# A change to a kernel

A Trainium2 kernel in raw Bass. Each change is traced through the code before it is run; then its result is given, and at the end why.

## The inputs

From the reference program:

~~~python
kernel_name = 'mk_flamingo_gated_d1_seqx_r8_9343a5'
~~~

The reference program's inputs, by name, type and shape:

~~~text
x: float32 [8, 128, 512]
ctx_4096: float32 [8, 128, 512]
mask_BxSxS2_ff1: float32 [8, 128, 128]
g_xattn: float32 [1]
g_ffn: float32 [1]
L0_xattn_wq: float32 [512, 4096]
L0_xattn_wk: float32 [512, 1024]
L0_xattn_wv: float32 [512, 1024]
L0_xattn_wo: float32 [4096, 512]
L0_ffn_W_gate: float32 [1376, 512]
L0_ffn_W_up: float32 [1376, 512]
L0_ffn_W_down: float32 [512, 1376]
~~~

## The kernel

This version passes the check below.

~~~python
from contextlib import ExitStack
import concourse.bass as bass
from concourse import mybir
P = 128
F32 = mybir.dt.float32
F32R = mybir.dt.float32r
ALU = mybir.AluOpType
ACT = mybir.ActivationFunctionType
AX_X = mybir.AxisListType.X
LN_EPS = 1e-5
MASKED = -1e9
NO_BOUND = 3e38
WARM = 8
RING = 8
def gated_cross_attention_block(
    nc: bass.Bass,
    x: bass.AP,
    ctx_t: bass.AP,
    mask: bass.AP,
    gates: bass.AP,
    wq: bass.AP,
    wk: bass.AP,
    wv: bass.AP,
    wo: bass.AP,
    w_ffn: bass.AP,
    rope: bass.AP,
    ident: bass.AP,
    out: bass.AP,
):
    B, S, DM = x.shape
    KC = DM // P
    G = wk.shape[0]
    HPG = wo.shape[1]
    FC = w_ffn.shape[0]
    HALF = B // 2
    ROWS = HALF * S
    UNITS = G * B
    PAIRS = G // 2
    STEPS = 2 * FC
    assert S == P and ROWS == 512 and DM == 512 and HPG == 4 and B == 8 and G == 8
    rope_order = [(0, 0, 0), (0, 1, 0)]
    rope_order += [(0, half, 1 + h) for half in range(2) for h in range(HPG)]
    rope_order += [(g, half, j) for g in range(1, G) for half in range(2) for j in range(1 + HPG)]
    rope_no = {unit: n for n, unit in enumerate(rope_order)}
    def rope_units(g, b):
        if g + 1 == G:
            return []
        half, h = b // HALF, b % HALF
        units = [(g + 1, half, 0)] if h == 0 else []
        return units + [(g + 1, half, 1 + h)]
    def late_weights(g, b):
        if b == 0 and g + 1 < G:
            return [("q", g + 1, 3)]
        if b in (1, 2) and g % 2 == 0 and g // 2 + 1 < PAIRS:
            return [("v", g // 2 + 1, b - 1)]
        if b >= 5 and g + 2 < G:
            return ([("k", g + 2, 0)] if b == 5 else []) + [("q", g + 2, b - 5)]
        if 1 <= b <= 5 and g == G - 1:
            return [[("gate", 0, 0), ("up", 0, 0), ("gate", 1, 0), ("up", 1, 0), ("down", 0, 0)][b - 1]]
        return []
    def step_weights(t):
        blocks = [("down", t + 1, 0)] if t + 1 < STEPS else []
        return blocks + ([("gate", t + 2, 0), ("up", t + 2, 0)] if t + 2 < STEPS else [])
    blocks = [("v", 0, 0), ("v", 0, 1), ("k", 0, 0)] + [("q", 0, h) for h in range(HPG)]
    blocks += [("o", 0, h) for h in range(HPG)] + [("k", 1, 0)] + [("q", 1, h) for h in range(3)]
    for g in range(G):
        if g >= 1:
            blocks += [("o", g, h) for h in range(HPG)]
        for b in range(B):
            blocks += late_weights(g, b)
    for t in range(STEPS):
        blocks += step_weights(t)
    block_no = {blk: n for n, blk in enumerate(blocks)}
    assert len(block_no) == len(blocks)
    dve_blocks = [("v", 0, 0), ("v", 0, 1), ("k", 0, 0)] + [("o", g, h) for g in (0, G - 1) for h in range(HPG)]
    pool_blocks = [blk for blk in blocks if blk not in dve_blocks]
    with ExitStack() as ctx:
        def sb(name, shape, dt=F32):
            return ctx.enter_context(nc.sbuf_tensor(name, shape, dt))
        def sem(name):
            return ctx.enter_context(nc.semaphore(name))
        xn_hi = sb("xn_hi", [P, 2, KC, ROWS], F32R)
        xn_lo = sb("xn_lo", [P, 2, KC, ROWS], F32R)
        c_hi = sb("c_hi", [P, 2, KC, ROWS], F32R)
        c_lo = sb("c_lo", [P, 2, KC, ROWS], F32R)
        wq_hi = sb("wq_hi", [P, HPG, KC * P], F32R)
        wq_lo = sb("wq_lo", [P, HPG, KC * P], F32R)
        wk_hi = sb("wk_hi", [P, KC * P], F32R)
        wk_lo = sb("wk_lo", [P, KC * P], F32R)
        wv_hi = sb("wv_hi", [P, KC, 2 * P], F32R)
        wv_lo = sb("wv_lo", [P, KC, 2 * P], F32R)
        wo_hi = sb("wo_hi", [P, HPG, DM], F32R)
        wo_lo = sb("wo_lo", [P, HPG, DM], F32R)
        v_hi = sb("v_hi", [P, B, 2 * P], F32R)
        v_lo = sb("v_lo", [P, B, 2 * P], F32R)
        pt_hi = sb("pt_hi", [P, HPG * P], F32R)
        pt_lo = sb("pt_lo", [P, HPG * P], F32R)
        ot_hi = sb("ot_hi", [P, 2, HPG * P], F32R)
        ot_lo = sb("ot_lo", [P, 2, HPG * P], F32R)
        acc = sb("acc", [P, B, DM])
        raw = sb("raw", [P, RING, DM])
        q_rot = sb("q_rot", [P, 2, HPG, ROWS])
        k_rot = sb("k_rot", [P, 2, ROWS])
        bound = sb("bound", [P, B, S])
        tables = sb("tables", [P, 4, P])
        cos_q, sin_q, cos_k, sin_k = (tables[:, n, :] for n in range(4))
        idn = sb("idn", [P, P])
        swap = sb("swap", [P, 2, ROWS])
        rope_c = sb("rope_c", [P, 2, ROWS])
        rope_s = sb("rope_s", [P, 2, ROWS])
        prob = sb("prob", [P, 3, HPG, P])
        nmax = sb("nmax", [P, 2, HPG])
        rsum = sb("rsum", [P, 2, HPG])
        rinv = sb("rinv", [P, 2, HPG])
        stats = sb("stats", [P, B, 6])
        meanvar = sb("meanvar", [P, B, 2])
        vareps = sb("vareps", [P, B])
        rstd = sb("rstd", [P, B])
        minus_mean = sb("minus_mean", [P, B])
        shift = sb("shift", [P, B])
        minus_half = sb("minus_half", [P, B])
        gate_in = sb("gate_in", [P, 2])
        gate_tanh = sb("gate_tanh", [P, 2])
        rows_first = prob[:, 0:2, :, :].rearrange("p n h k -> p n (h k)")
        rows_last = q_rot[:, 0, 0:2, :]
        bank = [ctx.enter_context(nc.psum_tensor(f"bank{n}", [P, 512], F32)) for n in range(8)]
        ps_rope = [bank[0], bank[1]]
        ps_v_first = [bank[2], bank[7], bank[5], bank[6]]
        ps_v = bank[2]
        ps_s = [bank[3], bank[7]]
        ps_pt, ps_o, ps_wo = bank[4], bank[5], bank[6]
        ps_x_first = [bank[4], bank[3]]
        ps_x_last = [bank[0], bank[1], bank[0], bank[1], bank[3], bank[4], bank[7], bank[2]]
        ps_gate = [bank[0], bank[1]]
        ps_up = [bank[2], bank[7]]
        ps_y = [bank[5], bank[6], bank[3], bank[4]]
        FW = 3 * DM
        flat_hi = c_hi[:, :, :, :].rearrange("p a k r -> p (a k r)")
        flat_lo = c_lo[:, :, :, :].rearrange("p a k r -> p (a k r)")
        fw_hi = [flat_hi[:, n * FW:(n + 1) * FW] for n in range(2)]
        fw_lo = [flat_lo[:, n * FW:(n + 1) * FW] for n in range(2)]
        silu = [rope_c[:, n, :] for n in range(2)]
        hid = [prob[:, n, :, :].rearrange("p h k -> p (h k)") for n in range(2)]
        hid_hi = [ot_hi[:, n, :] for n in range(2)]
        hid_lo = [ot_lo[:, n, :] for n in range(2)]
        ident_in, tables_in, mask_in, gates_in = sem("ident_in"), sem("tables_in"), sem("mask_in"), sem("gates_in")
        x_in = [sem(f"x_in{b}") for b in range(B)]
        c_in = [sem(f"c_in{b}") for b in range(B)]
        w_in = [sem(f"w_in{n}") for n in range(RING)]
        out_stored = sem("out_stored")
        w_hi_ok, w_lo_ok, w_lo_dve_ok = sem("w_hi_ok"), sem("w_lo_ok"), sem("w_lo_dve_ok")
        c_hi_ok, c_lo_ok, c_lo_dve_ok = sem("c_hi_ok"), sem("c_lo_ok"), sem("c_lo_dve_ok")
        ln_stats, ln_aggr, ln_var, ln_rstd, ln_shift, ln_rows = (
            sem(n) for n in ("ln_stats", "ln_aggr", "ln_var", "ln_rstd", "ln_shift", "ln_rows"))
        half_ok = sem("half_ok")
        xt_done, xn_hi_ok, xn_lo_ok = sem("xt_done"), sem("xn_hi_ok"), sem("xn_lo_ok")
        bound_cmp, bound_ok, tanh_ok = sem("bound_cmp"), sem("bound_ok"), sem("tanh_ok")
        rope_done, swap_ok, cos_ok, sin_ok, rot_ok = (
            sem(n) for n in ("rope_done", "swap_ok", "cos_ok", "sin_ok", "rot_ok"))
        v_done, v_hi_ok, v_lo_ok = sem("v_done"), sem("v_hi_ok"), sem("v_lo_ok")
        s_done, s_bound_ok, s_max_ok, exp_ok, rinv_ok, prob_ok = (
            sem(n) for n in ("s_done", "s_bound_ok", "s_max_ok", "exp_ok", "rinv_ok", "prob_ok"))
        pt_done, pt_hi_ok, pt_lo_ok = sem("pt_done"), sem("pt_hi_ok"), sem("pt_lo_ok")
        o_done, ot_hi_ok, ot_lo_ok = sem("o_done"), sem("ot_hi_ok"), sem("ot_lo_ok")
        wo_done, acc_ok = sem("wo_done"), sem("acc_ok")
        gate_done, up_done, dn_done = sem("gate_done"), sem("up_done"), sem("dn_done")
        silu_ok, hid_ok, hid_hi_ok, hid_lo_ok, y_done, y_ok = (
            sem(n) for n in ("silu_ok", "hid_ok", "hid_hi_ok", "hid_lo_ok", "y_done", "y_ok"))
        C_DVE = (0, 2, 5)
        C_POOL = tuple(b for b in range(B) if b not in C_DVE)
        def f32(ap):
            return ap.bitcast(F32)
        def part(t, b):
            return t[:, b // HALF, :, (b % HALF) * P:(b % HALF + 1) * P]
        def c_raw(b):
            return q_rot[:, b // HALF, b % HALF, :]
        def chunks(ap):
            return ap.rearrange("p (k r) -> p k r", k=KC)
        def heads(ap):
            return ap.rearrange("p (h r) -> p h r", h=HPG)
        def over_heads(ap):
            return ap.unsqueeze(1).broadcast_to([P, HPG, P])
        def rotated(unit):
            g, half, j = unit
            return k_rot[:, half, :] if j == 0 else q_rot[:, half, j - 1, :]
        def v_cols(g):
            return slice((g % 2) * P, (g % 2 + 1) * P)
        def weight(blk, hi):
            kind, n, m = blk
            if kind == "q":
                return (wq_hi if hi else wq_lo)[:, m, :]
            if kind == "k":
                return (wk_hi if hi else wk_lo)[:, :]
            if kind == "v":
                return (wv_hi if hi else wv_lo)[:, 2 * m:2 * m + 2, :].rearrange("p k r -> p (k r)")
            if kind == "o":
                return (wo_hi if hi else wo_lo)[:, m, :]
            at = ("gate", "up", "down").index(kind) * DM
            return (fw_hi if hi else fw_lo)[n % 2][:, at:at + DM]
        def weight_split(blk):
            if blk in dve_blocks:
                return w_lo_dve_ok, dve_blocks.index(blk) + 1
            return w_lo_ok, pool_blocks.index(blk) + 1
        block = ctx.enter_context(nc.Block())
        @block.sync
        def _(sp):
            def load_c(b):
                sp.dma_start(c_raw(b), ctx_t[b].rearrange("p k r -> p (k r)")).then_inc(c_in[b], 16)
            def load_x(b):
                sp.dma_start(acc[:, b, :], x[b]).then_inc(x_in[b], 16)
            def load_w(blk):
                n = block_no[blk]
                kind, i, m = blk
                if n >= RING:
                    sp.wait_ge(*weight_split(blocks[n - RING]))
                if kind == "q":
                    of = wq[i, m]
                elif kind == "k":
                    of = wk[i]
                elif kind == "v":
                    of = wv[i, m]
                elif kind == "o":
                    of = wo[i, m]
                else:
                    of = w_ffn[i % FC, ("gate", "up", "down").index(kind)]
                sp.dma_start(raw[:, n % RING, :], of).then_inc(w_in[n % RING], 16)
            def store(b):
                sp.wait_ge(y_ok, b + 1)
                sp.dma_start(out[b], acc[:, b, :]).then_inc(out_stored, 16)
            sp.dma_start(idn[:, :], ident).then_inc(ident_in, 16)
            load_c(0)
            load_w(("v", 0, 0))
            load_w(("v", 0, 1))
            for b in range(1, HALF):
                load_c(b)
            load_w(("k", 0, 0))
            for b in range(HALF):
                load_x(b)
            for b in range(HALF, B):
                load_c(b)
            sp.dma_start(tables[:, :, :], rope.rearrange("n p r -> p n r")).then_inc(tables_in, 16)
            for h in range(HPG):
                load_w(("q", 0, h))
            for b in range(HALF, B):
                load_x(b)
            sp.dma_start(bound[:, :, :], mask).then_inc(mask_in, 16)
            sp.dma_start(gate_in[:, :], gates).then_inc(gates_in, 16)
            for h in range(HPG):
                load_w(("o", 0, h))
            load_w(("k", 1, 0))
            for h in range(3):
                load_w(("q", 1, h))
            for g in range(G):
                if g >= 1:
                    for h in range(HPG):
                        load_w(("o", g, h))
                for b in range(B):
                    for blk in late_weights(g, b):
                        load_w(blk)
            for t in range(STEPS):
                for blk in step_weights(t):
                    load_w(blk)
                if t == FC + 1:
                    for b in range(HALF):
                        store(b)
            for b in range(HALF, B):
                store(b)
            sp.wait_ge(out_stored, 16 * B)
        @block.tensor
        def _(pe):
            def product(out_ps, lhs, rhs, first=True, last=True):
                (lh, ll), (rh, rl) = lhs, rhs
                pe.matmul(out_ps, lh, rh, start=first, stop=False)
                pe.matmul(out_ps, lh, rl, start=False, stop=False)
                return pe.matmul(out_ps, ll, rh, start=False, stop=last)
            def weights_ready(blk):
                pe.wait_ge(*weight_split(blk))
            def context_ready(b):
                if b in C_DVE:
                    pe.wait_ge(c_lo_dve_ok, C_DVE.index(b) + 1)
                else:
                    pe.wait_ge(c_lo_ok, C_POOL.index(b) + 1)
            def keep_clock(products):
                for _ in range(products):
                    pe.matmul(bank[3][:, 0:P], idn[:, :], idn[:, :], start=True, stop=True)
            def transpose_x(b, rows, ps):
                for k in range(KC):
                    mm = pe.transpose(ps[:, k * P:(k + 1) * P], rows[:, b % 2, k * P:(k + 1) * P], idn[:, :])
                mm.then_inc(xt_done, 1)
            def first_transpose_x(b):
                pe.wait_ge(ln_rows, b + 1)
                if b >= 2:
                    pe.wait_ge(xn_lo_ok, b - 1)
                transpose_x(b, rows_first, ps_x_first[b % 2])
            def last_transpose_x(b):
                pe.wait_ge(ln_rows, B + b + 1)
                if b in (2, 3):
                    pe.wait_ge(xn_lo_ok, B + b - 1)
                elif b in (6, 7):
                    pe.wait_ge(hid_ok, b - 4)
                transpose_x(b, rows_last, ps_x_last[b])
            def project_v(pair, b):
                n = pair * B + b
                if pair == 0:
                    context_ready(b)
                    weights_ready(("v", 0, 1))
                    if b >= 4:
                        pe.wait_ge(v_lo_ok, b - 3)
                    ps = ps_v_first[b % 4]
                else:
                    weights_ready(("v", pair, 1))
                    pe.wait_ge(v_lo_ok, n)
                    ps = ps_v
                for k in range(KC):
                    mm = product(ps[:, 0:2 * P], (part(c_hi, b)[:, k, :], part(c_lo, b)[:, k, :]),
                                 (wv_hi[:, k, :], wv_lo[:, k, :]), k == 0, k == KC - 1)
                mm.then_inc(v_done, 1)
            def project_rope(unit):
                g, half, j = unit
                n = rope_no[unit]
                if n >= 2:
                    pe.wait_ge(cos_ok, n - 1)
                if j == 0:
                    weights_ready(("k", g, 0))
                    w, act = (wk_hi[:, :], wk_lo[:, :]), (c_hi, c_lo)
                else:
                    weights_ready(("q", g, j - 1))
                    w, act = (wq_hi[:, j - 1, :], wq_lo[:, j - 1, :]), (xn_hi, xn_lo)
                for k in range(KC):
                    c = slice(k * P, (k + 1) * P)
                    mm = product(ps_rope[n % 2][:, :], (w[0][:, c], w[1][:, c]),
                                 (act[0][:, half, k, :], act[1][:, half, k, :]), k == 0, k == KC - 1)
                mm.then_inc(rope_done, 1)
            def scores(u):
                g, b = u // B, u % B
                half, r = b // HALF, slice((b % HALF) * P, (b % HALF + 1) * P)
                pe.wait_ge(rot_ok, rope_no[(g, half, HPG)] + 1)
                if u >= 2:
                    pe.wait_ge(exp_ok, u - 1)
                for h in range(HPG):
                    mm = pe.matmul(ps_s[u % 2][:, h * P:(h + 1) * P], q_rot[:, half, h, r], k_rot[:, half, r],
                                   start=True, stop=True)
                mm.then_inc(s_done, 1)
            def spread_probs(u):
                pe.wait_ge(prob_ok, u + 1)
                if u >= 1:
                    pe.wait_ge(pt_lo_ok, u)
                for h in range(HPG):
                    mm = pe.transpose(ps_pt[:, h * P:(h + 1) * P], prob[:, u % 3, h, :], idn[:, :])
                mm.then_inc(pt_done, 1)
            def weigh_values(u):
                g, b = u // B, u % B
                pe.wait_ge(pt_lo_ok, u + 1)
                pe.wait_ge(v_lo_ok, g // 2 * B + b + 1)
                if u >= 1:
                    pe.wait_ge(ot_lo_ok, u)
                product(ps_o[:, :], (v_hi[:, b, v_cols(g)], v_lo[:, b, v_cols(g)]),
                        (pt_hi[:, :], pt_lo[:, :])).then_inc(o_done, 1)
            def project_out(u):
                pe.wait_ge(ot_lo_ok, u + 1)
                if u >= 1:
                    pe.wait_ge(acc_ok, u)
                for h in range(HPG):
                    weights_ready(("o", u // B, h))
                    c = slice(h * P, (h + 1) * P)
                    product(ps_wo[:, :], (ot_hi[:, u % 2, c], ot_lo[:, u % 2, c]), (wo_hi[:, h, :], wo_lo[:, h, :]),
                            h == 0, h == HPG - 1).then_inc(wo_done, 1)
            def gate_or_up(t, kind, ps, done):
                weights_ready((kind, t, 0))
                half, at = t // FC, ("gate", "up").index(kind) * DM
                for k in range(KC):
                    c = slice(at + k * P, at + (k + 1) * P)
                    mm = product(ps[:, :], (fw_hi[t % 2][:, c], fw_lo[t % 2][:, c]),
                                 (xn_hi[:, half, k, :], xn_lo[:, half, k, :]), k == 0, k == KC - 1)
                mm.then_inc(done, 1)
            def gate(t):
                if t == 0 or t == FC:
                    pe.wait_ge(xn_lo_ok, B + HALF * (t // FC + 1))
                if t >= 2:
                    pe.wait_ge(silu_ok, t - 1)
                gate_or_up(t, "gate", ps_gate[t % 2], gate_done)
            def up(t):
                if t in (3, 4):
                    pe.wait_ge(xn_lo_ok, B + t + 4)
                elif t >= 2:
                    pe.wait_ge(hid_ok, t - 1)
                gate_or_up(t, "up", ps_up[t % 2], up_done)
            def down(t):
                first, last = t % FC == 0, t % FC == FC - 1
                pe.wait_ge(hid_lo_ok, t + 1)
                weights_ready(("down", t, 0))
                if t == FC:
                    pe.wait_ge(y_ok, HALF)
                for r in range(HALF):
                    if t == 0 and r == 1:
                        pe.wait_ge(acc_ok, UNITS)
                    if t == 0 and r >= 2:
                        pe.wait_ge(xn_lo_ok, B + r + 3)
                    c = slice(r * P, (r + 1) * P)
                    mm = product(ps_y[r][:, :], (hid_hi[t % 2][:, c], hid_lo[t % 2][:, c]),
                                 (fw_hi[t % 2][:, 2 * DM:], fw_lo[t % 2][:, 2 * DM:]), first, last)
                    if last:
                        mm.then_inc(y_done, 1)
                    elif r == HALF - 1:
                        mm.then_inc(dn_done, 1)
            pe.wait_ge(ident_in, 16)
            keep_clock(WARM)
            for b in range(4):
                project_v(0, b)
            project_rope((0, 0, 0))
            project_v(0, 4)
            project_v(0, 5)
            first_transpose_x(0)
            first_transpose_x(1)
            project_v(0, 6)
            project_v(0, 7)
            first_transpose_x(2)
            first_transpose_x(3)
            project_rope((0, 1, 0))
            pe.wait_ge(xn_lo_ok, HALF)
            project_rope((0, 0, 1))
            first_transpose_x(4)
            first_transpose_x(5)
            project_rope((0, 0, 2))
            first_transpose_x(6)
            first_transpose_x(7)
            project_rope((0, 0, 3))
            project_rope((0, 0, 4))
            pe.wait_ge(xn_lo_ok, B)
            project_rope((0, 1, 1))
            project_rope((0, 1, 2))
            pe.wait_ge(bound_ok, 1)
            scores(0)
            scores(1)
            project_rope((0, 1, 3))
            project_rope((0, 1, 4))
            scores(2)
            spread_probs(0)
            scores(3)
            for g in range(G):
                for b in range(B):
                    u = g * B + b
                    units = rope_units(g, b)
                    if u == 0:
                        project_rope(units[0])
                        weigh_values(0)
                        spread_probs(1)
                        project_rope(units[1])
                        continue
                    weigh_values(u)
                    if u + 1 < UNITS:
                        spread_probs(u + 1)
                    project_out(u - 1)
                    if u + 3 < UNITS:
                        scores(u + 3)
                    if g % 2 == 1 and g // 2 + 1 < PAIRS:
                        project_v(g // 2 + 1, b)
                    for unit in units:
                        project_rope(unit)
                    if g == G - 1 and 2 <= b <= 5:
                        last_transpose_x(b - 2)
                    if g == G - 1 and b == 6:
                        gate(0)
                    if g == G - 1 and b == 7:
                        up(0)
            project_out(UNITS - 1)
            gate(1)
            last_transpose_x(4)
            up(1)
            last_transpose_x(5)
            down(0)
            for t in range(1, STEPS):
                if t + 1 < STEPS:
                    gate(t + 1)
                    up(t + 1)
                if t <= 2:
                    last_transpose_x(t + 5)
                down(t)
        @block.scalar
        def _(act):
            def split_c(b):
                act.wait_ge(c_in[b], 16)
                act.activation(part(c_hi, b), chunks(c_raw(b)), ACT.Copy).then_inc(c_hi_ok, 1)
            def split_w(blk):
                n = block_no[blk]
                kind, i, m = blk
                act.wait_ge(w_in[n % RING], 16 * (n // RING + 1))
                if kind == "v" and i >= 1:
                    act.wait_ge(v_done, i * B)
                elif kind == "k" and i >= 1:
                    act.wait_ge(rope_done, rope_no[(i - 1, 1, 0)] + 1)
                elif kind == "q" and i >= 1:
                    act.wait_ge(rope_done, rope_no[(i - 1, 1, 1 + m)] + 1)
                elif kind == "o" and i >= 1:
                    act.wait_ge(wo_done, (i * B - 1) * HPG + m + 1)
                elif kind in ("gate", "up", "down") and i < 2:
                    act.wait_ge(rope_done, rope_no[(G - 1, 1, 0)] + 1)
                elif kind == "gate":
                    act.wait_ge(gate_done, i - 1)
                elif kind == "up":
                    act.wait_ge(up_done, i - 1)
                elif kind == "down":
                    if i - 2 == FC - 1:
                        act.wait_ge(y_done, HALF)
                    else:
                        act.wait_ge(dn_done, i - 1 if i - 2 < FC - 1 else i - 2)
                act.activation(weight(blk, True), raw[:, n % RING, :], ACT.Copy).then_inc(w_hi_ok, 1)
            def take_xn(b, total, ps):
                act.wait_ge(xt_done, total + 1)
                act.activation(part(xn_hi, b), chunks(ps[:, :]), ACT.Copy).then_inc(xn_hi_ok, 1)
            def first_row(b):
                act.wait_ge(ln_shift, b // HALF + 1)
                if b >= 2:
                    act.wait_ge(xt_done, b - 1)
                act.activation(rows_first[:, b % 2, :], acc[:, b, :], ACT.Identity,
                               bias=shift[:, b:b + 1], scale=rstd[:, b:b + 1]).then_inc(ln_rows, 1)
            def last_row(b):
                act.wait_ge(ln_shift, 2 + b + 1)
                if b >= 2:
                    act.wait_ge(xt_done, B + b - 1)
                act.activation(rows_last[:, b % 2, :], acc[:, b, :], ACT.Identity,
                               bias=shift[:, b:b + 1], scale=rstd[:, b:b + 1]).then_inc(ln_rows, 1)
            def first_xn(b):
                take_xn(b, b, ps_x_first[b % 2])
            def last_xn(b):
                take_xn(b, B + b, ps_x_last[b])
            def swap_halves(unit):
                n = rope_no[unit]
                ps = ps_rope[n % 2]
                act.wait_ge(rope_done, n + 1)
                if n >= 2:
                    act.wait_ge(sin_ok, n - 1)
                act.activation(swap[0:P // 2, n % 2, :], ps[P // 2:P, :], ACT.Copy)
                act.activation(swap[P // 2:P, n % 2, :], ps[0:P // 2, :], ACT.Copy).then_inc(swap_ok, 1)
            def take_v(pair, b):
                n = pair * B + b
                ps = ps_v_first[b % 4] if pair == 0 else ps_v
                act.wait_ge(v_done, n + 1)
                act.activation(v_hi[:, b, :], ps[:, 0:2 * P], ACT.Copy).then_inc(v_hi_ok, 1)
            def exponentials(u):
                act.wait_ge(s_max_ok, u + 1)
                for h in range(HPG):
                    e = act.activation(prob[:, u % 3, h, :], ps_s[u % 2][:, h * P:(h + 1) * P], ACT.Exp,
                                       bias=nmax[:, u % 2, h:h + 1], scale=-1.0, accum_out=rsum[:, u % 2, h:h + 1])
                e.then_inc(exp_ok, 1)
            def take_probs(u):
                act.wait_ge(pt_done, u + 1)
                act.activation(pt_hi[:, :], ps_pt[:, :], ACT.Copy).then_inc(pt_hi_ok, 1)
            def take_outputs(u):
                act.wait_ge(o_done, u + 1)
                act.activation(ot_hi[:, u % 2, :], ps_o[:, :], ACT.Copy).then_inc(ot_hi_ok, 1)
            split_c(0)
            split_w(("v", 0, 0))
            split_w(("v", 0, 1))
            split_c(1)
            split_c(2)
            split_c(3)
            split_w(("k", 0, 0))
            take_v(0, 0)
            take_v(0, 1)
            split_c(4)
            take_v(0, 2)
            split_c(5)
            take_v(0, 3)
            split_c(6)
            split_c(7)
            first_row(0)
            first_row(1)
            swap_halves((0, 0, 0))
            split_w(("q", 0, 0))
            take_v(0, 4)
            take_v(0, 5)
            first_xn(0)
            first_xn(1)
            first_row(2)
            first_row(3)
            split_w(("q", 0, 1))
            take_v(0, 6)
            take_v(0, 7)
            first_xn(2)
            first_xn(3)
            first_row(4)
            first_row(5)
            swap_halves((0, 1, 0))
            split_w(("q", 0, 2))
            split_w(("q", 0, 3))
            first_xn(4)
            first_xn(5)
            first_row(6)
            first_row(7)
            swap_halves((0, 0, 1))
            act.wait_ge(gates_in, 16)
            act.activation(gate_tanh[:, :], gate_in[:, :], ACT.Tanh).then_inc(tanh_ok, 1)
            first_xn(6)
            first_xn(7)
            swap_halves((0, 0, 2))
            act.wait_ge(bound_cmp, 1)
            act.activation(bound[:, :, :], bound[:, :, :], ACT.Copy, scale=-NO_BOUND, bias=-MASKED).then_inc(bound_ok, 1)
            swap_halves((0, 0, 3))
            split_w(("o", 0, 0))
            split_w(("o", 0, 1))
            swap_halves((0, 0, 4))
            split_w(("o", 0, 2))
            swap_halves((0, 1, 1))
            split_w(("o", 0, 3))
            exponentials(0)
            swap_halves((0, 1, 2))
            exponentials(1)
            split_w(("k", 1, 0))
            swap_halves((0, 1, 3))
            split_w(("q", 1, 0))
            take_probs(0)
            exponentials(2)
            swap_halves((0, 1, 4))
            exponentials(3)
            for g in range(G):
                for b in range(B):
                    u = g * B + b
                    units = rope_units(g, b)
                    if u == 0:
                        swap_halves(units[0])
                        take_outputs(0)
                        take_probs(1)
                        split_w(("q", 1, 1))
                        split_w(("q", 1, 2))
                        swap_halves(units[1])
                    else:
                        take_outputs(u)
                        if u + 1 < UNITS:
                            take_probs(u + 1)
                        if b == 0:
                            for h in range(HPG):
                                split_w(("o", g, h))
                        if g % 2 == 1 and g // 2 + 1 < PAIRS:
                            take_v(g // 2 + 1, b)
                        if g == G - 1 and 2 <= b <= 5:
                            last_row(b - 2)
                        if u + 3 < UNITS:
                            exponentials(u + 3)
                        for unit in units:
                            swap_halves(unit)
                    for blk in late_weights(g, b):
                        split_w(blk)
                    if g == G - 1 and 2 <= b <= 5:
                        last_xn(b - 2)
            for t in range(STEPS):
                if t == 0:
                    last_row(4)
                    last_row(5)
                act.wait_ge(gate_done, t + 1)
                act.activation(silu[t % 2], ps_gate[t % 2][:, :], ACT.Silu).then_inc(silu_ok, 1)
                if t + 1 < STEPS:
                    split_w(("down", t + 1, 0))
                act.wait_ge(hid_ok, t + 1)
                act.activation(hid_hi[t % 2][:, :], hid[t % 2], ACT.Copy).then_inc(hid_hi_ok, 1)
                if t == 0:
                    last_xn(4)
                    last_xn(5)
                    last_row(6)
                    last_row(7)
                if t in (1, 2):
                    last_xn(t + 5)
                if t + 2 < STEPS:
                    split_w(("gate", t + 2, 0))
                    split_w(("up", t + 2, 0))
        @block.vector
        def _(dve):
            def sub(out_lo, whole, hi):
                return dve.tensor_tensor(out_lo, whole, f32(hi), ALU.subtract)
            def split_c(b):
                dve.wait_ge(c_hi_ok, b + 1)
                sub(part(c_lo, b), chunks(c_raw(b)), part(c_hi, b)).then_inc(c_lo_dve_ok, 1)
            def split_w(blk):
                n = block_no[blk]
                dve.wait_ge(w_hi_ok, n + 1)
                sub(weight(blk, False), raw[:, n % RING, :], weight(blk, True)).then_inc(w_lo_dve_ok, 1)
            def ln_stat(b, total):
                if total < B:
                    dve.wait_ge(x_in[b], 16)
                else:
                    dve.wait_ge(acc_ok, UNITS - B + b + 1)
                dve.bn_stats(stats[:, b, :], acc[:, b, :]).then_inc(ln_stats, 1)
            def ln_moments(b, total):
                dve.wait_ge(ln_stats, total + 1)
                dve.bn_aggr(meanvar[:, b, :], stats[:, b, :]).then_inc(ln_aggr, 1)
            def ln_add_eps(b0, b1, aggregated):
                dve.wait_ge(ln_aggr, aggregated)
                dve.tensor_scalar(minus_mean[:, b0:b1], meanvar[:, b0:b1, 0], -1.0, None, ALU.mult)
                dve.tensor_scalar(vareps[:, b0:b1], meanvar[:, b0:b1, 1], LN_EPS, None, ALU.add).then_inc(ln_var, 1)
            def ln_last(b):
                ln_stat(b, B + b)
                ln_moments(b, B + b)
                ln_add_eps(b, b + 1, B + b + 1)
            def split_xn(b, total, ps):
                dve.wait_ge(xn_hi_ok, total + 1)
                sub(part(xn_lo, b), chunks(ps[:, :]), part(xn_hi, b)).then_inc(xn_lo_ok, 1)
            def first_xn(b):
                split_xn(b, b, ps_x_first[b % 2])
            def last_xn(b):
                split_xn(b, B + b, ps_x_last[b])
            def rope_cos(unit):
                n = rope_no[unit]
                dve.wait_ge(swap_ok, n + 1)
                if n >= 2:
                    dve.wait_ge(rot_ok, n - 1)
                dve.tensor_tensor(heads(rope_c[:, n % 2, :]), heads(ps_rope[n % 2][:, :]),
                                  over_heads(cos_k if unit[2] == 0 else cos_q), ALU.mult).then_inc(cos_ok, 1)
            def rope_sin(unit):
                n = rope_no[unit]
                dve.tensor_tensor(heads(rope_s[:, n % 2, :]), heads(swap[:, n % 2, :]),
                                  over_heads(sin_k if unit[2] == 0 else sin_q), ALU.mult).then_inc(sin_ok, 1)
            def rotate(unit):
                rope_cos(unit)
                rope_sin(unit)
            def split_v(pair, b):
                n = pair * B + b
                ps = ps_v_first[b % 4] if pair == 0 else ps_v
                dve.wait_ge(v_hi_ok, n + 1)
                sub(v_lo[:, b, :], ps[:, 0:2 * P], v_hi[:, b, :]).then_inc(v_lo_ok, 1)
            def row_max(u):
                ps = ps_s[u % 2]
                dve.wait_ge(s_done, u + 1)
                dve.tensor_tensor(heads(ps[:, :]), heads(ps[:, :]), over_heads(bound[:, u % B, :]),
                                  ALU.max).then_inc(s_bound_ok, 1)
                dve.wait_ge(s_bound_ok, u + 1)
                dve.tensor_reduce(nmax[:, u % 2, :], heads(ps[:, :]), AX_X, ALU.min).then_inc(s_max_ok, 1)
            def invert_sums(u):
                dve.wait_ge(exp_ok, u + 1)
                dve.reciprocal(rinv[:, u % 2, :], rsum[:, u % 2, :]).then_inc(rinv_ok, 1)
            def split_probs(u):
                dve.wait_ge(pt_hi_ok, u + 1)
                sub(pt_lo[:, :], ps_pt[:, :], pt_hi[:, :]).then_inc(pt_lo_ok, 1)
            def split_outputs(u):
                dve.wait_ge(ot_hi_ok, u + 1)
                sub(ot_lo[:, u % 2, :], ps_o[:, :], ot_hi[:, u % 2, :]).then_inc(ot_lo_ok, 1)
            def add_out(u):
                dve.wait_ge(wo_done, HPG * (u + 1))
                b = u % B
                dve.scalar_tensor_tensor(out=acc[:, b, :], in0=ps_wo[:, :], scalar=gate_tanh[:, 0:1],
                                         in1=acc[:, b, :], op0=ALU.mult, op1=ALU.add).then_inc(acc_ok, 1)
            split_c(0)
            split_w(("v", 0, 0))
            split_w(("v", 0, 1))
            split_c(2)
            split_w(("k", 0, 0))
            split_v(0, 0)
            ln_stat(0, 0)
            split_v(0, 1)
            ln_stat(1, 1)
            ln_stat(2, 2)
            split_v(0, 2)
            ln_stat(3, 3)
            for b in range(HALF):
                ln_moments(b, b)
            ln_add_eps(0, HALF, HALF)
            split_c(5)
            split_v(0, 3)
            dve.wait_ge(tables_in, 16)
            rotate((0, 0, 0))
            split_v(0, 4)
            split_v(0, 5)
            first_xn(0)
            first_xn(1)
            for b in range(HALF, B):
                ln_stat(b, b)
            for b in range(HALF, B):
                ln_moments(b, b)
            ln_add_eps(HALF, B, B)
            split_v(0, 6)
            split_v(0, 7)
            first_xn(2)
            first_xn(3)
            rotate((0, 1, 0))
            first_xn(4)
            first_xn(5)
            rotate((0, 0, 1))
            first_xn(6)
            first_xn(7)
            rotate((0, 0, 2))
            dve.wait_ge(mask_in, 16)
            dve.tensor_scalar(bound[:, :, :], bound[:, :, :], 0.0, None, ALU.not_equal).then_inc(bound_cmp, 1)
            rotate((0, 0, 3))
            split_w(("o", 0, 0))
            split_w(("o", 0, 1))
            rotate((0, 0, 4))
            split_w(("o", 0, 2))
            dve.wait_ge(bound_ok, 1)
            dve.wait_ge(tanh_ok, 1)
            rotate((0, 1, 1))
            split_w(("o", 0, 3))
            row_max(0)
            row_max(1)
            rope_cos((0, 1, 2))
            invert_sums(0)
            rope_sin((0, 1, 2))
            invert_sums(1)
            rotate((0, 1, 3))
            split_probs(0)
            row_max(2)
            rotate((0, 1, 4))
            invert_sums(2)
            row_max(3)
            for g in range(G):
                for b in range(B):
                    u = g * B + b
                    units = rope_units(g, b)
                    if u == 0:
                        rotate(units[0])
                        invert_sums(3)
                        split_outputs(0)
                        split_probs(1)
                        rotate(units[1])
                        continue
                    split_outputs(u)
                    if u + 1 < UNITS:
                        split_probs(u + 1)
                    add_out(u - 1)
                    if g == G - 1 and b == 0:
                        for h in range(HPG):
                            split_w(("o", g, h))
                    if g % 2 == 1 and g // 2 + 1 < PAIRS:
                        split_v(g // 2 + 1, b)
                    if u + 3 < UNITS:
                        row_max(u + 3)
                    if units:
                        rope_cos(units[0])
                    if g == G - 1 and 1 <= b <= HALF:
                        ln_last(b - 1)
                    if u + 3 < UNITS:
                        invert_sums(u + 3)
                    if units:
                        rope_sin(units[0])
                    for unit in units[1:]:
                        rotate(unit)
                    if g == G - 1 and 2 <= b <= 5:
                        last_xn(b - 2)
                    if g == G - 1 and b > HALF:
                        ln_last(b - 1)
            add_out(UNITS - 1)
            ln_last(B - 1)
            for t in range(STEPS):
                dve.wait_ge(silu_ok, t + 1)
                dve.wait_ge(up_done, t + 1)
                dve.tensor_tensor(hid[t % 2], ps_up[t % 2][:, :], silu[t % 2], ALU.mult).then_inc(hid_ok, 1)
                dve.wait_ge(hid_hi_ok, t + 1)
                sub(hid_lo[t % 2][:, :], hid[t % 2], hid_hi[t % 2][:, :]).then_inc(hid_lo_ok, 1)
                if t == 0:
                    last_xn(4)
                    last_xn(5)
                if t in (1, 2):
                    last_xn(t + 5)
                if t % FC == FC - 1:
                    for r in range(HALF):
                        b = t // FC * HALF + r
                        dve.wait_ge(y_done, b + 1)
                        dve.scalar_tensor_tensor(out=acc[:, b, :], in0=ps_y[r][:, :], scalar=gate_tanh[:, 1:2],
                                                 in1=acc[:, b, :], op0=ALU.mult, op1=ALU.add).then_inc(y_ok, 1)
        @block.gpsimd
        def _(pool):
            def sub(out_lo, whole, hi):
                return pool.tensor_tensor(out_lo, whole, f32(hi), ALU.subtract)
            def split_c(b):
                pool.wait_ge(c_hi_ok, b + 1)
                sub(part(c_lo, b), chunks(c_raw(b)), part(c_hi, b)).then_inc(c_lo_ok, 1)
            def split_w(blk):
                n = block_no[blk]
                pool.wait_ge(w_hi_ok, n + 1)
                sub(weight(blk, False), raw[:, n % RING, :], weight(blk, True)).then_inc(w_lo_ok, 1)
            def ln_scale(b0, b1, count):
                pool.wait_ge(ln_var, count)
                pool.tensor_tensor(rstd[:, b0:b1], vareps[:, b0:b1], minus_half[:, b0:b1],
                                   ALU.pow).then_inc(ln_rstd, 1)
                pool.wait_ge(ln_rstd, count)
                pool.tensor_tensor(shift[:, b0:b1], minus_mean[:, b0:b1], rstd[:, b0:b1],
                                   ALU.mult).then_inc(ln_shift, 1)
            def ln_last(b):
                ln_scale(b, b + 1, 2 + b + 1)
            def rotate(unit):
                n = rope_no[unit]
                pool.wait_ge(cos_ok, n + 1)
                pool.wait_ge(sin_ok, n + 1)
                pool.tensor_tensor(rotated(unit), rope_c[:, n % 2, :], rope_s[:, n % 2, :], ALU.add).then_inc(rot_ok, 1)
            def normalise(u):
                pool.wait_ge(rinv_ok, u + 1)
                p4 = prob[:, u % 3, :, :]
                pool.tensor_tensor(p4, p4, rinv[:, u % 2, :].unsqueeze(2).broadcast_to([P, HPG, P]),
                                   ALU.mult).then_inc(prob_ok, 1)
            pool.memset(minus_half[:, :], -0.5).then_inc(half_ok, 1)
            pool.wait_ge(half_ok, 1)
            split_c(1)
            split_c(3)
            split_c(4)
            ln_scale(0, HALF, 1)
            split_c(6)
            split_c(7)
            rotate((0, 0, 0))
            split_w(("q", 0, 0))
            split_w(("q", 0, 1))
            ln_scale(HALF, B, 2)
            rotate((0, 1, 0))
            split_w(("q", 0, 2))
            split_w(("q", 0, 3))
            for h in range(HPG):
                rotate((0, 0, 1 + h))
            rotate((0, 1, 1))
            normalise(0)
            rotate((0, 1, 2))
            normalise(1)
            split_w(("k", 1, 0))
            rotate((0, 1, 3))
            split_w(("q", 1, 0))
            normalise(2)
            rotate((0, 1, 4))
            normalise(3)
            for g in range(G):
                for b in range(B):
                    u = g * B + b
                    units = rope_units(g, b)
                    if u == 0:
                        rotate(units[0])
                        split_w(("q", 1, 1))
                        split_w(("q", 1, 2))
                        units = units[1:]
                    elif b == 0 and g + 1 < G:
                        for h in range(HPG):
                            split_w(("o", g, h))
                    if 4 <= u + 3 < UNITS:
                        normalise(u + 3)
                    for unit in units:
                        rotate(unit)
                    for blk in late_weights(g, b):
                        split_w(blk)
                    if g == G - 1 and b >= 1:
                        ln_last(b - 1)
            ln_last(B - 1)
            for t in range(STEPS):
                for blk in step_weights(t):
                    split_w(blk)
def rope_tables(n_rows, dim, np):
    inv_freq = 1.0 / np.float32(10000.0) ** (np.arange(0, dim, 2, dtype=np.float32) / np.float32(dim))
    ang = np.arange(n_rows, dtype=np.float32)[:, None] * inv_freq[None, :].astype(np.float32)
    cos, sin = np.cos(ang), np.sin(ang)
    cos = np.concatenate([cos, cos], axis=1)
    sin = np.concatenate([-sin, sin], axis=1)
    by = -1.0 / np.sqrt(np.float64(dim))
    return np.stack([cos.T * by, sin.T * by, cos.T, sin.T]).astype(np.float32)
def kernel(x, ctx_4096, mask_BxSxS2_ff1, g_xattn, g_ffn, L0_xattn_wq, L0_xattn_wk, L0_xattn_wv, L0_xattn_wo,
           L0_ffn_W_gate, L0_ffn_W_up, L0_ffn_W_down):
    import numpy as np
    import concourse.bacc as bacc
    from concourse.bass_utils import run_bass_kernel_spmd
    x, c, mask, g_x, g_f, wq, wk, wv, wo, w_gate, w_up, w_down = (
        np.asarray(a) for a in (x, ctx_4096, mask_BxSxS2_ff1, g_xattn, g_ffn, L0_xattn_wq, L0_xattn_wk,
                                L0_xattn_wv, L0_xattn_wo, L0_ffn_W_gate, L0_ffn_W_up, L0_ffn_W_down))
    B, S, DM = x.shape
    KC, G = DM // P, wk.shape[1] // P
    HPG = wq.shape[1] // (G * P)
    F = w_gate.shape[0]
    FC = -(-F // P)
    pad = FC * P - F
    def kcols(w, heads):
        return w.reshape(KC, P, G, heads, P).transpose(2, 3, 1, 0, 4).reshape(G, heads, P, KC * P)
    def chunked(w):
        return np.pad(w, ((0, pad), (0, 0))).reshape(FC, P, KC, P).transpose(0, 3, 2, 1).reshape(FC, P, KC * P)
    wv_pairs = wv.reshape(2, KC // 2, P, G // 2, 2 * P).transpose(3, 0, 2, 1, 4).reshape(G // 2, 2, P, KC * P)
    down = np.pad(w_down.T, ((0, pad), (0, 0))).reshape(FC, P, DM)
    gates = np.empty((P, 2), x.dtype)
    gates[:, 0], gates[:, 1] = g_x[0], g_f[0]
    arrays = {
        "x": x,
        "ctx_t": c.reshape(B, S, KC, P).transpose(0, 3, 2, 1),
        "mask": mask.transpose(1, 0, 2),
        "gates": gates,
        "wq": kcols(wq, HPG),
        "wk": kcols(wk, 1)[:, 0],
        "wv": wv_pairs,
        "wo": wo.reshape(G, HPG, P, DM),
        "w_ffn": np.stack([chunked(w_gate), chunked(w_up), down], axis=1),
        "rope": rope_tables(S, P, np),
        "ident": np.eye(P, dtype=np.float32),
    }
    arrays = {f"in_{n}": np.ascontiguousarray(a) for n, a in arrays.items()}
    nc = bacc.Bacc("TRN2", target_bir_lowering=False, num_devices=1, dynamic_dma_scratch_size=1024)
    ins = [nc.dram_tensor(n, a.shape, mybir.dt.from_np(a.dtype), kind="ExternalInput").ap() for n, a in arrays.items()]
    out = nc.dram_tensor("out_0", (B, S, DM), F32, kind="ExternalOutput").ap()
    gated_cross_attention_block(nc, *ins, out)
    r = run_bass_kernel_spmd(nc, [arrays], core_ids=[0])
    return r.results[0]["out_0"]
~~~

## The check

Each version is built for the chip and then run in the instruction-level simulator with its race detector on. The run must end, and the outputs must be finite and agree with the reference within bounds. A version can fail by a data race, a semaphore race, a deadlock, NaN or inf, wrong values, a read of memory that it has not written, or a refusal by the build. The simulator fills memory that was never written with NaN and refuses most reads of bytes that still belong to an earlier tile. The race detector takes semaphore waits and drains, with what follows from them, as order. Queue order serves between TensorE's matmuls and transposes, except in the row-tile case below; on another engine it does not order a compute instruction's write after an earlier compute instruction's read, whatever the distance. It also counts as data races, when nothing orders them, two engines on one PSUM bank and 32-partition quadrant, reads included; two matmuls from different row tiles of one tiling mode into one bank and quadrant; and two Pool instructions in which different Q7 cores both read or both write the same 16 partitions, the cores being counted from each operand's start partition. A wait on an engine's compute instruction covers its earlier compute instructions. Most reads of SBUF or PSUM bytes last written under another tensor's name are refused, padding included.

## Change 1, to the kernel above

~~~diff
--- before.py
+++ after.py
@@ -591,11 +591,11 @@
             swap_halves((0, 0, 1))
             act.wait_ge(gates_in, 16)
             act.activation(gate_tanh[:, :], gate_in[:, :], ACT.Tanh).then_inc(tanh_ok, 1)
+            act.wait_ge(bound_cmp, 1)
+            act.activation(bound[:, :, :], bound[:, :, :], ACT.Copy, scale=-NO_BOUND, bias=-MASKED).then_inc(bound_ok, 1)
             first_xn(6)
             first_xn(7)
             swap_halves((0, 0, 2))
-            act.wait_ge(bound_cmp, 1)
-            act.activation(bound[:, :, :], bound[:, :, :], ACT.Copy, scale=-NO_BOUND, bias=-MASKED).then_inc(bound_ok, 1)
             swap_halves((0, 0, 3))
             split_w(("o", 0, 0))
             split_w(("o", 0, 1))
@@ -603,15 +603,15 @@
             split_w(("o", 0, 2))
             swap_halves((0, 1, 1))
             split_w(("o", 0, 3))
+            swap_halves((0, 1, 2))
             exponentials(0)
-            swap_halves((0, 1, 2))
             exponentials(1)
             split_w(("k", 1, 0))
             swap_halves((0, 1, 3))
             split_w(("q", 1, 0))
+            swap_halves((0, 1, 4))
             take_probs(0)
             exponentials(2)
-            swap_halves((0, 1, 4))
             exponentials(3)
             for g in range(G):
                 for b in range(B):
@@ -770,6 +770,8 @@
             split_v(0, 7)
             first_xn(2)
             first_xn(3)
+            dve.wait_ge(mask_in, 16)
+            dve.tensor_scalar(bound[:, :, :], bound[:, :, :], 0.0, None, ALU.not_equal).then_inc(bound_cmp, 1)
             rotate((0, 1, 0))
             first_xn(4)
             first_xn(5)
@@ -777,8 +779,6 @@
             first_xn(6)
             first_xn(7)
             rotate((0, 0, 2))
-            dve.wait_ge(mask_in, 16)
-            dve.tensor_scalar(bound[:, :, :], bound[:, :, :], 0.0, None, ALU.not_equal).then_inc(bound_cmp, 1)
             rotate((0, 0, 3))
             split_w(("o", 0, 0))
             split_w(("o", 0, 1))
@@ -795,18 +795,18 @@
             rope_sin((0, 1, 2))
             invert_sums(1)
             rotate((0, 1, 3))
+            row_max(2)
             split_probs(0)
-            row_max(2)
+            row_max(3)
             rotate((0, 1, 4))
             invert_sums(2)
-            row_max(3)
+            invert_sums(3)
             for g in range(G):
                 for b in range(B):
                     u = g * B + b
                     units = rope_units(g, b)
                     if u == 0:
                         rotate(units[0])
-                        invert_sums(3)
                         split_outputs(0)
                         split_probs(1)
                         rotate(units[1])
@@ -909,8 +909,8 @@
             split_w(("k", 1, 0))
             rotate((0, 1, 3))
             split_w(("q", 1, 0))
+            rotate((0, 1, 4))
             normalise(2)
-            rotate((0, 1, 4))
             normalise(3)
             for g in range(G):
                 for b in range(B):
~~~

### Trace

1. The diff, hunk by hunk.
 - ACT: the `bound` affine (`bound_cmp` wait, `bound_ok` inc) moves before `first_xn(6)`.
 - ACT: `swap_halves((0,1,2))` moves before `exponentials(0)`, and `swap_halves((0,1,4))` before `take_probs(0)`; these touch swap, banks 0/1 and prob.
 - DVE: the `mask_in` wait and `not_equal` move before `rotate((0,1,0))`.
 - DVE: `row_max(2)` moves ahead of `split_probs(0)`, `row_max(3)` ahead of `rotate((0,1,4))`, and `invert_sums(3)` ahead of `rotate(units[0])`; these touch nmax, rsum, rinv and banks 3/7.
 - Pool: `rotate((0,1,4))` moves before `normalise(2)`.

2. Rope numbers: (0,0,0)=0, (0,1,0)=1, (0,0,1..4)=2..5, (0,1,1..4)=6..9, (1,0,0)=10.

3. Can the mask move stall? The mask DMA follows loads of blocks 0 to 6, all below RING, so SP waits on nothing before it. DVE increments `bound_cmp`, and ACT's `act.wait_ge(bound_cmp, 1)` comes after swap n=2, which needs only work independent of it. DVE's write waits `mask_in`, ACT's waits `bound_cmp`, and `row_max(0)` follows `dve.wait_ge(bound_ok, 1)`. No cycle, and the bytes are ordered.

4. Can swap n=7 before `exponentials(0)` stall? It needs `rope_done` 8 and `sin_ok` 6. PE issues product 7 before `scores(0)`, needing `cos_ok` 6 (unit 5). Both are reachable. DVE's `row_max(0)` and `row_max(1)` need only scores, whose PE waits are `bound_ok` and `rot_ok` 6.

5. Can swap n=9 before `take_probs(0)` stall? It needs `rope_done` 10, hence `cos_ok` 8, from `rope_cos((0,1,2))`, and `sin_ok` 8, whose sine follows `invert_sums(0)`. `exponentials(0)` is earlier on ACT. It closes.

6. DVE's new order: `row_max(2)` wants `s_done` 3; `scores(2)` wants `exp_ok` 1. `split_probs(0)` wants `pt_hi_ok` 1, from `spread_probs(0)` with `prob_ok` 1. `row_max(3)` wants `s_done` 4; `scores(3)` wants `exp_ok` 2. `rotate` n=9 wants `rot_ok` 8, which is Pool's unit 7. `invert_sums(2)` and `(3)` want `exp_ok` 3 and 4, met by ACT once `s_max_ok` is 3 and 4. Pool's rotate n=9 needs `cos_ok`/`sin_ok` 10, before DVE's invert 2. There is no deadlock.

7. Reuse of nmax and rsum: `row_max(2)` rewrites nmax slot 0 after `scores(2)` waited `exp_ok` 1. Exp(2) rewrites rsum slot 0 after `s_max_ok` 3, and DVE completed `invert_sums(0)` before that. For slot 1 the same holds through `exp_ok` 2 and `s_max_ok` 4, with `invert_sums(1)` earlier.

8. Prob slot 0, written by exp(3): `take_probs(0)` waited `pt_done` 1, so PE's read of slot 0 has ended.

9. rinv slot 0: does `invert_sums(2)` overwrite while `normalise(0)` reads? Pool order is rotate 6, normalise(0), rotate 7. DVE's cosine n=9 executes `dve.wait_ge(rot_ok, n - 1)`, that is 8, incremented by rotate 7, which covers normalise(0). Ordered.

10. rinv slot 1: `dve.reciprocal(rinv[:, u % 2, :], ...)` with u=3 rewrites what `normalise(1)` reads on Pool. Pool order: rotate 7 (`rot_ok` 8), normalise(1) (`prob_ok` 2), `split_w(("k",1,0))`, rotate 8 (`rot_ok` 9). Formerly `rotate(units[0])`, n=10, stood first, and its wait for `rot_ok` 9 covered normalise(1). Now DVE's highest prior wait is `rot_ok` 8, incremented before normalise(1).

11. Is there an indirect path? `invert_sums(3)` waits `exp_ok` 4. Exp(3) waits `s_max_ok` 4, from `row_max(3)`, from `scores(3)`. PE's Pool waits up to there are `rot_ok` 6, `prob_ok` 1, and `w_lo_ok` for q(0,3) at most. ACT's split of k(1,0) and q(1,0) depends on raw loads 11 and 12, which wait for Pool's splits of q(0,0) and q(0,1), long before normalise(1). ACT's take_probs(0) reaches only `prob_ok` 1. The swaps depend on DVE's `sin_ok` and PE's `rope_done`. No path includes `prob_ok` 2, `rot_ok` 9 or the k(1,0) split.

12. So Pool's read of rinv[:,1,:] and DVE's later write have no order. The loop's later inversions keep their places: `invert_sums(4)` follows a cosine in trip u=1, untouched by the diff.

13. Pool's swap of rotate 9 and normalise(2): `rot_ok` still counts in rope order, and normalise(2) waits `rinv_ok` 3. Nothing breaks there.

14. Weighing: no stall, no space change, no illegal operand. The single finding is the write-after-read on rinv slot 1, left open whatever the timing since the detector counts only semaphore paths. The forecast is a data race between `invert_sums(3)` and `normalise(1)`.

Verdict before the run: it fails with a data race (chance of passing: 4 in 100).

### Result

The version failed with a data race.

~~~text
RaceCondition: Single-core race (core 0)
WRITE(rinv) without proper synchronization with prior op READ(rinv) which is Pool instruction #29, but this WRITE is only synchronized with Pool instructions through #28.
Prior Instruction I-8337 :  PL TensorTensor wait:S[rinv_ok]>=2 out=[dt.float32@prob_set+512:[[1536, 128], [1, 512]]] in=[dt.float32@prob_set+512:[[1536, 128], [1, 512]], dt.float32@rinv_set+4:[[8, 128], [1, 4], [0, 128]]] op=AluOpType.mult  update:S[prob_ok]++1
Current Instruction I-7003 : DVE Reciprocal wait:S[exp_ok]>=4 out=[dt.float32@rinv_set+4:[[8, 128], [1, 4]]] in=[dt.float32@rsum_set+4:[[8, 128], [1, 4]]]  update:S[rinv_ok]++1
~~~

## Trying a fix

Steps 10 to 12 found it: DVE's Reciprocal with `exp_ok` 4, `invert_sums(3)`, writes `rinv` slot 1 while Pool #29, `normalise(1)`, may still read it. The repair supplies that read's completion, `prob_ok` 2, and keeps the moved line in place.

~~~diff
--- before.py
+++ after.py
@@ -801,4 +801,5 @@
             rotate((0, 1, 4))
             invert_sums(2)
+            dve.wait_ge(prob_ok, 2)
             invert_sums(3)
             for g in range(G):
~~~

Pool raises `prob_ok` to 2 only when `normalise(1)` ends, so the reciprocal follows its read. That instruction needs `rinv_ok` 2 and the rope work of unit 7, all earlier on DVE, so the new wait closes no cycle. Later increments of `prob_ok` come from Pool after the two counted. `invert_sums(2)` is covered by `rot_ok` 8, and later inversions keep their order. The remaining risk is a hidden second fault, which the other moved lines do not suggest. Chance of passing: 95 in 100.

The patched version passed the check.

The pass confirms that the wait for `prob_ok` 2 supplies the missing order and that no other fault stops this version in the simulator (not run on a chip). It cures the fault and adds no broader order than needed: `normalise(1)` is the reader itself. It gives up any overlap of that read with `invert_sums(3)`, and keeps every moved line. The pass does not prove each hunk alone. Putting `invert_sums(3)` back after `rotate(units[0])` would be another place to mend.

## Why change 1 failed

The check's rule decides: on different engines, a write after a read needs a semaphore wait or a drain, or what follows from them, that orders it after the read. Before the change, the `dve.wait_ge(rot_ok, n - 1)` of rope unit 10, which the diff moved `invert_sums(3)` ahead of, gave that order, though it was written for the rope slots. The Trainium skill's architecture page says that engines run in parallel, synchronize only through semaphores, and that unsynced access is a real hazard, so a chip can be harmed if Pool is late (not run).

The trace in hindsight. Step 10 decided it, with step 11 excluding an indirect path. The result settles the pair and the missing order.

Step 11 is false in "PE's Pool waits up to there are `rot_ok` 6, `prob_ok` 1, and `w_lo_ok` for q(0,3) at most": PE also waits for `c_lo_ok` up to 5 through `context_ready`. Those increments come from Pool's context splits, before rotate 0, so the conclusion holds.

Step 14 is false in "the detector counts only semaphore paths": drains count too; none is printed here.

The pass of the patched version, which keeps the moved lines, supports the no-deadlock findings of steps 3 to 6 in the simulator.

To carry over. When an instruction moves earlier past a wait on another engine, check whether that wait also protected its destination slot from that engine's earlier reader, and compare the semaphore value still waited for with the one incremented after that read.
